# A change to a kernel

A Trainium2 kernel in raw Bass. Each change is traced through the code before it is run; then its result is given, and at the end why.

## The inputs

From the reference program:

~~~python
kernel_name = 'mk_gnn_resnorm_d2_gnn_r8_86a6dd'
~~~

The reference program's inputs, by name, type and shape:

~~~text
x: float32 [6250, 48]
src: int32 [200000]
dst: int32 [200000]
edge_attr_40: float32 [200000, 40]
edge_weight: float32 [200000]
node_type_119: int32 [6250]
node_vec: float32 [6250]
L1_gnn_W1: float32 [48, 40]
L1_gnn_b1: float32 [48]
L1_gnn_W2: float32 [48, 48]
L1_gnn_b2: float32 [48]
L1_gnn_emb: float32 [119, 32]
L1_gnn_adaptW: float32 [32, 32]
L1_gnn_gamma: float32 [48]
L1_gnn_beta: float32 [48]
~~~

## The kernel

This version passes the check below. Parts that the changes do not touch are left out, as marked.

~~~python
from contextlib import ExitStack, contextmanager
from math import pi
import concourse.bass as bass
from concourse import mybir
F32 = mybir.dt.float32
BF16 = mybir.dt.bfloat16
F16 = mybir.dt.float16
I32 = mybir.dt.int32
U32 = mybir.dt.uint32
ALU = mybir.AluOpType
ACT = mybir.ActivationFunctionType
AX = mybir.AxisListType.X
# ... lines 13 to 24 left out
def gnn(nc, x, src, dst, edge_attr, edge_weight, node_type, node_vec, W1, b1, W2, b2, emb, adaptW, gamma, beta, out):
# ... lines 26 to 37 left out
    with ExitStack() as ctx:
# ... lines 39 to 67 left out
        NWIN = 49
        PROP = 24
        W0 = NWIN - PROP
# ... lines 71 to 81 left out
        WT = 32
# ... lines 83 to 93 left out
        assert 2 * W0 == ND and FILLED < W0
# ... lines 95 to 272 left out
        def index_edges(pair_k, pair_b, zero, win, io_k, dst_sb, src_sb, ew, et, zt, s_edges, s_zt, s_zd, s_degT):
            with ExitStack() as c:
# ... lines 275 to 328 left out
                with nc.Block() as block:
# ... lines 330 to 371 left out
                    def _(pool):
# ... lines 373 to 383 left out
                        win.pool_start(pool)
# ... lines 385 to 515 left out
                            nc.vector.tensor_tensor(combo[:, :, :], dl[:, :, :], f_i[:, :, :], ALU.add).then_inc(s_pair, 1)
                            if 1 <= g < NG - 1:
                                types(g + 1)
                        nc.vector.drain().then_inc(s_deg, 1)
                        nc.vector.tensor_reduce(bad[:, 2:3], degp[:, :, :].rearrange("p c d -> p (c d)"), AX, ALU.add)
                        nc.vector.drain().then_inc(s_bad, 1)
                        dve.wait_ge(s_badT, 1)
                        nc.vector.tensor_reduce(flags[:, 2:3], bad_row[:, 0:2], AX, ALU.add)
                        nc.vector.tensor_scalar(flags[:, 0:1], bad_row[:, 2:3], float(E), None, ALU.not_equal)
        def edge_windows(c):
            CT = 8
            chunks = [(a, min(a + CT, WT)) for a in range(0, WT, CT)]
            pairs_of = lambda q: (chunks[q][1] - chunks[q][0]) // 2
            assert WT % CT == 0 and len(chunks) % 2 == 0
            MC = len(chunks)
            NW = 19
            kwin = sb("w_kwin", [P, WT], I32, c)
            cwin = sb("w_cwin", [P, WT], F32, c)
            attr = sb("w_attr", [P, WT, R], F32, c)
            attrT = sb("w_attrT", [2 * R, CT // 2, P], F32, c)
            hid = sb("w_hid", [2 * H + 1, CT // 2, P], F32, c)
            f_i = sb("w_fi", [P, 5, WT], I32, c)
            d_f = sb("w_df", [P, WT], F32, c)
            base_e = sb("w_basee", [P, WT], F32, c)
            same = sb("w_same", [P, WT], BF16, c)
            diag = sb("w_diag", [P, P], BF16, c)
            before = sb("w_before", [P, P], BF16, c)
            label = sb("w_label", [P, 1], F32, c)
            held = sb("w_held", [P, 1], F32, c)
            whole = sb("w_whole", [P, 1], F32, c)
            carry = sb("w_carry", [P, NB], F32, c)
            firsts = sb("w_firsts", [P, NB], F32, c)
            off_b = sb("w_offb", [P, NB], BF16, c)
            ahead = sb("w_ahead", [P, 1], F32, c)
            meta = sb("w_meta", [P, WT, 3], F32, c)
            inv = sb("w_inv", [P, WT], F32, c)
            sx = sb("w_sx", [P, WT], F32, c)
            sxb = sb("w_sxb", [P, WT], BF16, c)
            dcol = sb("w_dcol", [P, 1], F32, c)
            home = sb("w_home", [P, WT], F32, c)
            rcol = sb("w_rcol", [P, 1], F32, c)
            io_s = sb("w_ios", [P, NB, WT], BF16, c)
            cont = sb("w_cont", [P, NB, WT], BF16, c)
            go_on = sb("w_goon", [P, WT], BF16, c)
            oh = sb("w_oh", [P, NB, WT], BF16, c)
            run = sb("w_run", [P, NB, WT], BF16, c)
            tot = sb("w_tot", [P, NB], BF16, c)
            to_here = sb("w_tohere", [P, P], BF16, c)
            rk = sb("w_rk", [P, NB, WT], BF16, c)
            rank = sb("w_rank", [P, WT], F32, c)
            rmax = sb("w_rmax", [P, 1], F32, c)
            pos = sb("w_pos", [P, WT], F32, c)
            slot = sb("w_slot", [P, WT], U32, c)
            pay = sb("w_pay", [P, WT, PW], F32, c)
            pT = ps("w_pT", [P, 512], c=c)
            pH = ps("w_pH", [P, 512], c=c)
            pG = ps("w_pG", [P, 2, 512], c=c)
            pR = ps("w_pR", [P, 512], c=c)
            seed = dram("seed", [CT * P, 4])
            s_init, s_kf, s_win, s_attr = sem("w_init"), sem("w_kf"), sem("w_win"), sem("w_attr")
            s_T, s_aT, s_h, s_hid, s_g = sem("w_T"), sem("w_aT"), sem("w_h"), sem("w_hid"), sem("w_g")
            s_pay, s_free = sem("w_pay"), sem("w_free")
            s_sc = [sem(f"w_sc{q}") for q in range(MC)]
            s_diag, s_lab, s_tot, s_off, s_offb, s_ch = sem("w_diag"), sem("w_lab"), sem("w_tot"), sem("w_off"), sem("w_offb"), sem("w_ch")
            s_pe, s_pool, s_sp = sem("w_pe"), sem("w_pool"), sem("w_sp")
            last_n = chunks[-1][1] - chunks[-1][0]
            def load_keys(sp, w):
                at = sp.value_load(block_at[0:1, bass.ds(w, 1)], min_val=0, max_val=E - WE)
                sp.wait_ge(s_kf, w + 1)
                sp.sem_inc(s_sp, 1)
                sp.dma_start(kwin[:, :], keyT[bass.ds(at, WE)].rearrange("(p j) -> p j", p=P)).then_inc(s_win, 16)
                sp.dma_start(cwin[:, :], cwT[bass.ds(at, WE)].rearrange("(p j) -> p j", p=P)).then_inc(s_win, 16)
                return at
            def load_attr(sp, w, at):
                sp.wait_ge(s_T, w * MC + MC)
                sp.sem_inc(s_sp, 1)
                sp.dma_start(attr[:, :, :], edge_attr[bass.ds(at, WE), :].rearrange("(p j) f -> p j f", p=P)).then_inc(s_attr, 16)
            def pool_start(pool):
                pool.wait_ge(s_init, 1)
                for n in range(last_n):
                    pool.dma_start(seed[n * P:(n + 1) * P, :], ones[:, 0:4]).then_inc(s_sc[MC - 1], 16)
                pool.wait_ge(s_sc[MC - 1], 16 * last_n)
                pool.sem_inc(s_free, MC - 1)
            def scatter(pool, w, before_each=None):
                for q, (a, b) in enumerate(chunks):
                    pool.wait_ge(s_pay, w * MC + q + 3)
                    pool.sem_inc(s_pool, 1)
                    for t in range(a, b):
                        if before_each:
                            before_each(t)
                        pool.indirect_dma_start(slotT, bass.IndirectOffsetOnAxis(ap=slot[:, t:t + 1], axis=0), pay[:, t, :], None,
                                                bounds_check=SLOTS - 1, oob_is_err=False).then_inc(s_sc[q], 16)
                    v = (q - 1) % MC
                    n = 16 * (chunks[v][1] - chunks[v][0])
                    pool.wait_ge(s_sc[v], w * n + n)
                    pool.sem_inc(s_free, 1)
            def pool_end(pool):
                pool.wait_ge(s_sc[MC - 1], 16 * last_n * (NWIN + 1))
            def pe_start(pe):
                pe.sem_inc(s_T, MC)
                pe.sem_inc(s_h, 1)
                pe.sem_inc(s_g, 1)
            def transposes(pe, w, q):
                if q == 0:
                    pe.wait_ge(s_attr, w * 16 + 16)
                    pe.sem_inc(s_pe, 1)
                pe.wait_ge(s_aT, w * MC + q + 1)
                pe.sem_inc(s_pe, 1)
                for i in range(pairs_of(q)):
                    t = chunks[q][0] + 2 * i
                    x_ = nc.tensor.transpose(pT[0:2 * R, i * P:(i + 1) * P], attr[:, t:t + 2, :].rearrange("p t f -> p (t f)"), ident[:, :])
                x_.then_inc(s_T, 1)
            def hidden(pe, w, q):
                n = pairs_of(q)
                pe.wait_ge(s_aT, w * MC + q + 2)
                pe.wait_ge(s_hid, w * MC + q + 1)
                pe.sem_inc(s_pe, 1)
                nc.tensor.matmul(pH[0:2 * H, 0:n * P], w1T2[:, :],
                                 attrT[:, 0:n, :].rearrange("r t e -> r (t e)")).then_inc(s_h, 1)
            def gates(pe, w, q):
                pe.wait_ge(s_hid, w * MC + q + 2)
                pe.wait_ge(s_pay, w * MC + q + 1)
                pe.sem_inc(s_pe, 1)
                for i in range(pairs_of(q)):
                    x_ = nc.tensor.matmul(pG[:, q % 2, i * 2 * H:(i + 1) * 2 * H], hid[:, i, :], w2T2[:, :])
                x_.then_inc(s_g, 1)
            def pe_parts(pe, w, n):
                if 2 <= n < MC + 2:
                    gates(pe, w, n - 2)
                if 1 <= n < MC + 1:
                    hidden(pe, w, n - 1)
                if n < MC:
                    transposes(pe, w, n)
            def labels(pe, w):
                pe.wait_ge(s_diag, w + 1)
                nc.tensor.matmul(pR[:, P:2 * P], ones_w[:, :], diag[:, :]).then_inc(s_lab, 1)
            def offsets(pe, w):
                pe.wait_ge(s_tot, w + 1)
                nc.tensor.matmul(pR[:, 0:NB], before[:, :], tot[:, :]).then_inc(s_off, 1)
            def act_offsets(act, w):
                act.wait_ge(s_off, w + 1)
                nc.scalar.activation(off_b[:, :], pR[:, 0:NB], ACT.Copy).then_inc(s_offb, 1)
            def act_start(act):
                act.wait_ge(s_init, 1)
                nc.scalar.activation(hid[:, :, :].rearrange("h t e -> h (t e)"),
                                     ones[0:2 * H + 1, 0:1].to_broadcast([2 * H + 1, CT // 2 * P]), ACT.Copy).then_inc(s_hid, 1)
                act.wait_ge(s_hid, 1)
                act.sem_inc(s_aT, 1)
            def act_parts(act, w, n):
                if 1 <= n < MC + 1:
                    q = n - 1
                    m = pairs_of(q)
                    act.wait_ge(s_h, w * MC + q + 2)
                    act.wait_ge(s_g, w * MC + q + 1)
                    nc.scalar.activation(hid[0:2 * H, 0:m, :].rearrange("h t e -> h (t e)"), pH[0:2 * H, 0:m * P],
                                         ACT.Silu, bias=b1c2[:, :]).then_inc(s_hid, 1)
                if n < MC:
                    m = pairs_of(n)
                    act.wait_ge(s_T, w * MC + n + 1 + MC)
                    act.wait_ge(s_h, w * MC + n + 1)
                    nc.scalar.activation(attrT[:, 0:m, :].rearrange("r t e -> r (t e)"), pT[0:2 * R, 0:m * P],
                                         ACT.Copy).then_inc(s_aT, 1)
            def dve_start(dve):
                nc.vector.memset(pay[:, :, :], 0.0)
                nc.vector.memset(slot[:, :], 0)
                nc.vector.memset(go_on[:, :], 0.0)
                nc.vector.memset(dcol[:, :], 0.0)
                nc.vector.memset(rtop[:, :], 0.0)
                nc.vector.memset(dtop[:, :], 0.0)
                nc.vector.memset(held[:, :], -1.0)
                nc.vector.memset(carry[:, :], 0.0)
                nc.vector.tensor_scalar(to_here[:, :], above_b[:, :], last_p[:, :], None, ALU.add)
                nc.vector.drain().then_inc(s_init, 1)
                dve.sem_inc(s_kf, 1)
                dve.sem_inc(s_pay, 2)
            def window_chain(dve, w, done):
                chain = Chain(dve, s_ch, w * NW)
                chain.n = done
                return chain
            def fields(dve, w):
                step = window_chain(dve, w, 0)
                dve.wait_ge(s_win, w * 32 + 32)
                nc.vector.tensor_copy(meta[:, :, 0:1], cwin[:, :].unsqueeze(2))
                nc.vector.tensor_scalar(f_i[:, 1, :], kwin[:, :], 20, None, ALU.logical_shift_right)
                nc.vector.tensor_scalar(f_i[:, 0, :], kwin[:, :], 7, 63, ALU.logical_shift_right, ALU.bitwise_and)
                nc.vector.tensor_scalar(f_i[:, 2, :], kwin[:, :], P - 1, None, ALU.bitwise_and)
                step(nc.vector.tensor_scalar(f_i[:, 3, :], kwin[:, :], 13, P - 1, ALU.logical_shift_right, ALU.bitwise_and))
                dve.sem_inc(s_kf, 1)
                nc.vector.tensor_copy(rcol[:, :], repeated[:, bass.ds(w, 1)])
                nc.vector.tensor_scalar(f_i[:, 4, :], f_i[:, 1, :], float(-(-65536 // DG)), None, ALU.mult)
                step(nc.vector.tensor_copy(d_f[:, :], f_i[:, 1, :]))
                step(nc.vector.tensor_scalar(diag[:, :], ident_b[:, :], d_f[:, 0:1], None, ALU.mult))
                dve.sem_inc(s_diag, 1)
                nc.vector.tensor_tensor(label[:, :], held[:, :], d_f[:, WT - 1:WT], ALU.subtract)
                nc.vector.tensor_scalar(sx[:, :], f_i[:, 0, :], rcol[:, :], None, ALU.add)
                nc.vector.tensor_scalar(f_i[:, 4, :], f_i[:, 4, :], 16, None, ALU.logical_shift_right)
                nc.vector.tensor_tensor(go_on[:, 1:WT], d_f[:, 1:WT], d_f[:, 0:WT - 1], ALU.is_equal)
                nc.vector.tensor_scalar(same[:, :], d_f[:, :], d_f[:, 0:1], None, ALU.is_equal)
                step(nc.vector.tensor_tensor(ahead[:, :], d_f[:, WT - 1:WT], dcol[:, :], ALU.subtract))
                nc.vector.scalar_tensor_tensor(label[:, :], label[:, :], last_p[:, :], d_f[:, WT - 1:WT], ALU.mult, ALU.add)
                nc.vector.tensor_scalar(meta[:, :, 1:3], f_i[:, 2:4, :].rearrange("p c t -> p t c"), 1.0, None, ALU.add)
                nc.vector.tensor_copy(sxb[:, :], sx[:, :])
                nc.vector.scalar_tensor_tensor(base_e[:, :], f_i[:, 4, :], float(NB * DG * P - DG), d_f[:, :], ALU.mult, ALU.add)
                nc.vector.tensor_scalar(home[:, :], sx[:, :], HOME, -float(DG), ALU.mult, ALU.add)
                nc.vector.tensor_scalar(dcol[:, :], dcol[:, :], 1.0, None, ALU.add)
                nc.vector.tensor_tensor(dtop[:, :], dtop[:, :], ahead[:, :], ALU.max)
                step(nc.vector.tensor_copy(cont[:, :, :], go_on[:, :].unsqueeze(1).to_broadcast([P, NB, WT])))
                nc.vector.tensor_copy(held[:, :], d_f[:, WT - 1:WT])
                nc.vector.tensor_tensor(whole[:, :], d_f[:, 0:1], d_f[:, WT - 1:WT], ALU.is_equal)
                nc.vector.tensor_tensor(home[:, :], home[:, :], base_e[:, :], ALU.add)
                step(nc.vector.tensor_tensor(oh[:, :, :], io_s[:, :, :], sxb[:, :].unsqueeze(1).to_broadcast([P, NB, WT]), ALU.is_equal))
                assert step.n == 6
            def counts(dve, w):
                step = window_chain(dve, w, 6)
                flat = lambda a: a[:, :, :].rearrange("p s j -> p (s j)")
                step(nc.vector.tensor_tensor_scan(flat(run), flat(cont), flat(oh), 0.0, ALU.mult, ALU.add))
                dve.wait_ge(s_lab, w + 1)
                nc.vector.scalar_tensor_tensor(before[:, :], pR[:, P:2 * P], label[:, :], to_here[:, :], ALU.is_equal, ALU.mult)
                step(nc.vector.tensor_tensor(firsts[:, :], carry[:, :], run[:, :, WT - 1], ALU.subtract))
                step(nc.vector.scalar_tensor_tensor(tot[:, :], firsts[:, :], last_p[:, :], run[:, :, WT - 1], ALU.mult, ALU.add))
                dve.sem_inc(s_tot, 1)
                assert step.n == 9
            def ranks(dve, w, part):
                step = window_chain(dve, w, {1: 9, 2: 10, 3: 13}[part])
                if part == 1:
                    dve.wait_ge(s_offb, w + 1)
                    nc.vector.scalar_tensor_tensor(carry[:, :], off_b[:, :], whole[:, :], run[:, :, WT - 1], ALU.mult, ALU.add)
                    step(nc.vector.tensor_tensor(rk[:, :, :], off_b[:, :].unsqueeze(2).to_broadcast([P, NB, WT]),
                                                 same[:, :].unsqueeze(1).to_broadcast([P, NB, WT]), ALU.mult))
                if part == 2:
                    step(nc.vector.tensor_tensor(rk[:, :, :], rk[:, :, :], run[:, :, :], ALU.add))
                    step(nc.vector.tensor_tensor(rk[:, :, :], rk[:, :, :], oh[:, :, :], ALU.mult))
                    step(nc.vector.tensor_reduce(rank[:, :], rk[:, :, :].rearrange("p s j -> p j s"), AX, ALU.add))
                if part == 3:
                    nc.vector.tensor_reduce(rmax[:, :], rank[:, :], AX, ALU.max)
                    step(nc.vector.scalar_tensor_tensor(pos[:, :], rank[:, :], float(DG), home[:, :], ALU.mult, ALU.add))
                    step(nc.vector.tensor_tensor(rtop[:, :], rtop[:, :], rmax[:, :], ALU.max))
                    assert step.n == 15
            def rows_out(dve, w, q):
                a, b = chunks[q]
                step = window_chain(dve, w, 15 + q)
                dve.wait_ge(s_g, w * MC + q + 2)
                dve.wait_ge(s_free, w * MC + q + 1)
                nc.vector.tensor_copy(pay[:, a:b, H:PW], meta[:, a:b, :])
                nc.vector.tensor_copy(slot[:, a:b], pos[:, a:b])
                step(nc.vector.tensor_tensor(pay[:, a:b, 0:H], pG[:, q % 2, 0:(b - a) * H].rearrange("p (t f) -> p t f", f=H),
                                             meta[:, a:b, 0].unsqueeze(2).to_broadcast([P, b - a, H]), ALU.mult))
                dve.sem_inc(s_pay, 1)
            win = Windows()
            win.turns, win.chunks = MC + 2, MC
            win.io_s, win.rtop, win.dtop, win.pT = io_s, rtop, dtop, pT
            win.labels, win.act_offsets = labels, act_offsets
            win.pG, win.pR = pG, pR
            win.load_keys, win.load_attr = load_keys, load_attr
            win.pool_start, win.scatter, win.pool_end = pool_start, scatter, pool_end
            win.pe_start, win.pe_parts, win.offsets = pe_start, pe_parts, offsets
            win.act_start, win.act_parts = act_start, act_parts
            win.dve_start, win.fields, win.counts, win.ranks, win.rows_out = dve_start, fields, counts, ranks, rows_out
            return win
        def adjacency(win, pair_k, pair_b, zero, io_k, s_zd, s_degT):
            NBAT = 8
            PT = GB // NBAT
            OB = 8
            with ExitStack() as c:
                ohb = sb("ohb", [P, OB, PT, P], BF16, c)
                ohk = sb("ohk", [P, OB, PT, KG], BF16, c)
                adj = sb("adj", [P, 2, NB, P], BF16, c)
                pA = ps("pA", [P, 2, 512], c=c)
                s_clear, s_turn, s_poolgo = sem("a_clear"), sem("a_turn"), sem("a_poolgo")
                s_node = sem("a_node")
                s_oh, s_grp, s_ev = sem("a_oh"), sem("a_grp"), sem("a_ev")
                s_st = [sem("a_st0"), sem("a_st1")]
                with nc.Block() as block:
                    MARKS = 2 * NBAT
                    @block.sync
                    def _(sp):
                        at_zd = 16 * DG
                        with sp.Fori(0, FILLED) as w:
                            at_w = win.load_keys(sp, w)
                            win.load_attr(sp, w, at_w)
                            sp.wait_ge(s_zd, w * 32 + at_zd)
                            sp.sem_inc(s_clear, 1)
                            for n in range(2):
                                sp.dma_start(stretch(2 * w + DG + n), zero[:, :].unsqueeze(1)).then_inc(s_zd, 16)
                        sp.wait_ge(s_zd, 16 * (DG + 2 * FILLED))
                        sp.wait_ge(s_degT, 16)
                        node_in(sp, x_sb, x, s_node)
                        sp.dma_start(gb[:, 0, :], gamma.rearrange("(o n) -> o n", o=1).to_broadcast([P, H])).then_inc(s_node, 16)
                        sp.dma_start(gb[:, 1, :], beta.rearrange("(o n) -> o n", o=1).to_broadcast([P, H])).then_inc(s_node, 16)
                        with nc.allow_non_contiguous_dma(reason="a word per node"):
                            node_in(sp, mult.rearrange("p (b o) -> p b o", o=1), node_vec.rearrange("(n o) -> n o", o=1), s_node)
                            node_in(sp, z_sb.rearrange("p (b o) -> p b o", o=1), node_type.rearrange("(n o) -> n o", o=1), s_node)
                            sp.dma_start(deg[:, :], degT.rearrange("(b p) -> p b", p=P)).then_inc(s_degT, 16)
                        with sp.Fori(FILLED, W0) as w:
                            at_w = win.load_keys(sp, w)
                            win.load_attr(sp, w, at_w)
                            sp.sem_inc(s_clear, 1)
                        sp.wait_ge(s_degT, 32)
# ... lines 814 to 820 stand in the diff
                                pool.sem_inc(s_poolgo, 1)
                            win.scatter(pool, w, in_single)
                    @block.vector
                    def _(dve):
                        twos = lambda n: io_k[:, 0:n].rearrange("p (a t) -> p a t", t=2).unsqueeze(1).to_broadcast([P, PT, n // 2, 2])
                        def one_hots(D, b):
                            at = bass.ds(D * GB + b * PT, PT)
                            dve.wait_ge(s_grp, D * (2 * NBAT) + 2 * b + 2)
                            nc.vector.tensor_tensor(ohb[:, b % OB, :, :].rearrange("p q (a t) -> p q a t", t=2), twos(P),
                                                    pair_b[:, at, :].unsqueeze(2).to_broadcast([P, PT, P // 2, 2]), ALU.is_equal)
                            last = nc.vector.tensor_tensor(ohk[:, b % OB, :, :].rearrange("p q (a t) -> p q a t", t=2), twos(KG),
                                                           pair_k[:, at, :].unsqueeze(2).to_broadcast([P, PT, KG // 2, 2]), ALU.is_equal)
                            last.then_inc(s_oh, 1)
                        with dve.Fori(0, W0) as w:
                            for turn in range(MARKS):
                                one_hots(2 * w + turn // NBAT, turn % NBAT)
                                if turn == 0:
                                    win.fields(dve, w)
                                if turn == 3:
                                    win.counts(dve, w)
                                if 8 <= turn < 11:
                                    win.ranks(dve, w, turn - 7)
                                if 11 <= turn < 15:
                                    win.rows_out(dve, w, turn - 11)
                    @block.tensor
                    def _(pe):
                        pe.sem_inc(s_grp, 2 * OB)
                        def batch(D, b):
                            pe.wait_ge(s_oh, D * NBAT + b + 1)
                            pe.sem_inc(s_turn, 1)
                            for g in range(2):
                                n = 2 * b + g
                                pe.wait_ge(s_ev, D * (2 * NBAT) + n + 1)
                                for j in range(PT // 2):
                                    m = nc.tensor.matmul(pA[:, n % 2, j * KG:(j + 1) * KG], ohb[:, b % OB, g * (PT // 2) + j, :],
                                                         ohk[:, b % OB, g * (PT // 2) + j, :])
                                m.then_inc(s_grp, 1)
                        with pe.Fori(0, W0) as w:
                            for turn in range(MARKS):
                                batch(2 * w + turn // NBAT, turn % NBAT)
                                if turn % 2 and turn // 2 < win.turns:
                                    win.pe_parts(pe, w, turn // 2)
                                if turn == 0:
                                    win.labels(pe, w)
                                if turn == 4:
                                    win.offsets(pe, w)
                        pe.sem_inc(s_turn, 2 * MARKS)
                    @block.scalar
                    def _(act):
                        for u in range(2):
                            act.dma_start(adjT[u, :, 0:P], zero[:, 0:P // 2].bitcast(BF16)).then_inc(s_st[u], 16)
                        act.sem_inc(s_ev, 2)
                        def block_out(D, u, it, parts):
                            for n in range(2 * NBAT):
                                act.wait_ge(s_grp, D * (2 * NBAT) + n + 1 + 2 * OB)
                                if n == 0:
                                    act.wait_ge(s_st[u], it * 16 + 16)
                                nc.scalar.activation(adj[:, u, :, n * PT:(n + 1) * PT].rearrange("p s (j d) -> p s j d", d=GR),
                                                     pA[:, n % 2, 0:PT // 2 * KG].rearrange("p (j s d) -> p s j d", s=NB, d=GR), ACT.Copy).then_inc(s_ev, 1)
                                if n % 2:
                                    parts(n // 2)
                            act.wait_ge(s_ev, D * (2 * NBAT) + 2 * NBAT + 2)
                            act.dma_start(adjT[bass.ds(D, 1), :, :].rearrange("o p f -> p (o f)"),
                                          adj[:, u, :, :].rearrange("p s d -> p (s d)")).then_inc(s_st[u], 16)
                        with act.Fori(0, W0) as w:
                            for u in range(2):
                                def parts(b):
                                    turn = u * NBAT + b
                                    if turn % 2 and turn // 2 < win.turns:
                                        win.act_parts(act, w, turn // 2)
                                    if turn == 4:
                                        win.act_offsets(act, w)
                                block_out(2 * w + u, u, w, parts)
                        for u in range(2):
                            act.wait_ge(s_st[u], 16 * (ND // 2 + 1))
        def split(dve, parts, rest, step):
            step(nc.vector.tensor_scalar(parts[0], rest, 1.0, None, ALU.mult))
            step(nc.vector.tensor_tensor(rest, rest, parts[0], ALU.subtract))
            step(nc.vector.tensor_scalar(parts[1], rest, 1.0, None, ALU.mult))
            step(nc.vector.tensor_tensor(parts[2], rest, parts[1], ALU.subtract))
        def layer_norm_parts(name, t, tmp):
            s_var, s_std = sem(name + "_var"), sem(name + "_std")
            wide = lambda a: a[:, :].unsqueeze(2).to_broadcast([P, NB, H])
            def vector(dve):
                nc.vector.tensor_reduce(s1[:, :], t, AX, ALU.add)
                nc.vector.drain()
                nc.vector.tensor_scalar(s1[:, :], s1[:, :], 1.0 / H, None, ALU.mult)
                nc.vector.drain()
                nc.vector.tensor_tensor(t, t, wide(s1), ALU.subtract)
                nc.vector.drain()
                nc.vector.tensor_tensor(tmp, t, t, ALU.mult)
                nc.vector.drain()
                nc.vector.tensor_reduce(s2[:, :], tmp, AX, ALU.add).then_inc(s_var, 1)
                dve.wait_ge(s_std, 1)
                nc.vector.reciprocal(s2[:, :], s1[:, :])
                nc.vector.drain()
                nc.vector.tensor_tensor(t, t, wide(s2), ALU.mult)
                nc.vector.drain()
            def scalar(act):
                act.wait_ge(s_var, 1)
                nc.scalar.activation(s1[:, :], s2[:, :], ACT.Sqrt, bias=epsc[:, :], scale=1.0 / H).then_inc(s_std, 1)
            return vector, scalar
        def propagate(win, h_all):
            MD = 5
            NM = ND // MD
            assert NM * STEPS // 2 == PROP + 1 and NM % 2 == 0
            halves = [(0, 3), (3, 5)]
            H3 = 3 * H
            with ExitStack() as c:
                adj = sb("p_adj", [P, MD, NB * P], BF16, c)
                parts = sb("p_parts", [P, NB, 3, H], BF16, c)
                nparts = sb("p_nparts", [P, ND, 3, H], BF16, c)
                g_all = sb("p_g", [P, ND, H], F32, c)
                dinv = sb("p_dinv", [P, ND], F32, c)
                dinv02 = sb("p_dinv02", [P, ND], F32, c)
                root = sb("p_root", [P, ND], F32, c)
                rest = sb("p_rest", [P, 3, H], F32, c)
                acc = sb("p_acc", [P, 3, H], F32, c)
                pL = ps("pL", [P, 2, 512], c=c)
                s_dv, s_ds = sem("p_dv"), sem("p_ds")
                s_A = [sem(f"p_A{q}") for q in range(MD)]
                s_pz = sem("p_pz")
                s_upd = [sem("p_upd0"), sem("p_upd1")]
                s_gp = sem("p_gp")
                s_ch, s_gone, s_spgo = sem("p_ch"), sem("p_gone"), sem("p_spgo")
                wide = lambda a, n: a.unsqueeze(2).to_broadcast([P, n, H])
                NCH = 18
                TURNS0 = 4
                cuts = ((0, 13), (13, 25), (25, 37), (37, NB))
                TURN = 2 * MD * len(cuts)
                s_turn, s_spgo2 = sem("p_turn"), sem("p_poolgo")
                def iterations(eng, body, before=None, after=None):
                    half = NM // 2
                    def turns(k, m2, w):
                        for v in range(2):
                            body(k * NM + 2 * m2 + v, (2 * m2 + v) * MD, v, w)
                    with eng.Fori(0, STEPS - 1) as k:
                        if before:
                            before(k)
                        with eng.Fori(0, half) as m2:
                            turns(k, m2, k * half + m2 + W0)
                        if after:
                            after(k)
                    if before:
                        before(STEPS - 1)
                    with eng.Fori(0, half - 1) as m2:
                        turns(STEPS - 1, m2, m2 + ((STEPS - 1) * half + W0))
                    turns(STEPS - 1, half - 1, None)
                with nc.Block() as block:
                    @block.sync
                    def _(sp):
                        def body(it, D, v, w):
                            for q in range(MD):
                                sp.wait_ge(s_pz, it * MD + q + 1)
                                sp.sem_inc(s_spgo, 1)
                                sp.dma_start(adj[:, q, :], adjT[bass.ds(D + q, 1), :, :].rearrange("o p f -> p (o f)")).then_inc(s_A[q], 16)
                                if w is not None and v == 0 and q == 0:
                                    at = win.load_keys(sp, w)
                                    win.load_attr(sp, w, at)
# ... lines 980 to 985 stand in the diff
                                pool.sem_inc(s_spgo2, 1)
                            win.scatter(pool, w, in_step)
                        win.pool_end(pool)
                    @block.tensor
                    def _(pe):
                        pe.sem_inc(s_pz, MD)
                        def before(k):
                            pe.wait_ge(s_gp, k + 1)
                            pe.sem_inc(s_gone, 1)
                        def body(it, D, v, w):
                            piece = 0
                            for q in range(MD):
                                half = 0 if q < halves[0][1] else 1
                                o = q - halves[half][0]
                                pe.wait_ge(s_A[q], it * 16 + 16)
                                if o == 0:
                                    pe.wait_ge(s_upd[half], it + 1)
                                for a, b in cuts:
                                    pe.sem_inc(s_turn, 1)
                                    for n in range(a, b):
                                        x_ = nc.tensor.matmul(pL[:, half, o * H3:(o + 1) * H3], adj[:, q, n * P:(n + 1) * P],
                                                              parts[:, n, :, :].rearrange("p t f -> p (t f)"), start=n == 0, stop=n == NB - 1)
                                    if b == NB:
                                        x_.then_inc(s_pz, 1)
                                    if w is not None and piece % 5 == 0 and piece // 5 < TURNS0:
                                        turn = piece // 5 + v * TURNS0
                                        if turn < win.turns:
                                            win.pe_parts(pe, w, turn)
                                    if w is not None and v == 0 and piece == 3:
                                        win.labels(pe, w)
                                    if w is not None and v == 0 and piece == 10:
                                        win.offsets(pe, w)
                                    piece += 1
                        iterations(pe, body, before=before)
                    @block.scalar
                    def _(act):
                        act.wait_ge(s_dv, 1)
                        nc.scalar.activation(root[:, :], root[:, :], ACT.Sqrt).then_inc(s_ds, 1)
                        with act.Fori(W0, NWIN) as w:
                            for turn in range(win.turns):
                                win.act_parts(act, w, turn)
                                if turn == 2:
                                    win.act_offsets(act, w)
                    @block.vector
                    def _(dve):
                        nc.vector.tensor_scalar(root[:, :], deg[:, :], 1.0, None, ALU.add).then_inc(s_dv, 1)
                        nc.vector.memset(g_all[:, ND - 1, :], 0.0)
                        dve.wait_ge(s_ds, 1)
                        nc.vector.reciprocal(dinv[:, :], root[:, :])
                        nc.vector.drain()
                        nc.vector.tensor_scalar(dinv02[:, :], dinv[:, :], 1.0 - ALPHA, None, ALU.mult)
                        nc.vector.tensor_tensor(g_all[:, 0:NB, :], x_sb[:, :, :], wide(dinv[:, 0:NB], NB), ALU.mult)
                        nc.vector.drain()
                        nc.vector.tensor_copy(h_all[:, :, :], g_all[:, :, :])
                        nc.vector.drain()
                        split(dve, [parts[:, :, t, :] for t in range(3)], h_all[:, 0:NB, :], lambda i: nc.vector.drain())
                        nc.vector.drain().then_inc(s_gp, 1)
                        dve.sem_inc(s_upd[0], 1)
                        dve.sem_inc(s_upd[1], 1)
                        def update(it, D, step, half):
                            a, b = halves[half]
                            n = b - a
                            at = bass.ds(D + a, n)
                            dve.wait_ge(s_pz, it * MD + b + MD)
                            step(nc.vector.tensor_reduce(acc[:, 0:n, :], pL[:, half, 0:n * H3].rearrange("p (d t f) -> p d f t", t=3, f=H), AX, ALU.add))
                            dve.sem_inc(s_upd[half], 1)
                            step(nc.vector.tensor_tensor(acc[:, 0:n, :], acc[:, 0:n, :], g_all[:, at, :], ALU.add))
                            step(nc.vector.tensor_tensor(acc[:, 0:n, :], acc[:, 0:n, :], wide(dinv02[:, at], n), ALU.mult))
                            step(nc.vector.scalar_tensor_tensor(h_all[:, at, :], x_all[:, at, :], ALPHA, acc[:, 0:n, :], ALU.mult, ALU.add))
                            step(nc.vector.tensor_tensor(rest[:, 0:n, :], h_all[:, at, :], wide(dinv[:, at], n), ALU.mult))
                            nc.vector.tensor_scalar(g_all[:, at, :], rest[:, 0:n, :], 1.0, None, ALU.mult)
                            split(dve, [nparts[:, at, t, :] for t in range(3)], rest[:, 0:n, :], step)
                        def body(it, D, v, w):
                            step = Chain(dve, s_ch, it * NCH)
                            if w is None:
                                update(it, D, step, 0)
                            elif v == 0:
                                win.fields(dve, w)
                                win.counts(dve, w)
                                for part in (1, 2, 3):
# ... lines 1066 to 1080 left out
        def convolve(agg, dst_h, h_all, spare):
            with ExitStack() as c:
# ... lines 1083 to 1134 left out
                def source_blocks(eng, body):
                    for k in range(UN * NCK):
                        body(0, k, k, False)
                    with eng.Fori(1, TRI) as it:
# ... lines 1139 to 1149 left out
                with nc.Block() as block:
                    @block.sync
                    def _(sp):
# ... lines 1153 to 1183 left out
                        with sp.Fori(0, TRI) as it:
# ... lines 1185 to 1520 left out
        def general_path():
            with ExitStack() as c:
# ... lines 1523 to 1542 left out
                def add_pass(name, table, W, key, other, messages):
                    s_free = sem(name + "_free")
# ... lines 1545 to 1557 left out
                    with nc.Block() as block:
                        @block.gpsimd
                        def _(pool):
                            pool.sem_inc(s_free, 1)
                            with pool.Fori(0, ST) as t:
# ... lines 1563 to 1576 left out
                                pool.sem_inc(s_free, 1)
                        @block.vector
                        def _(dve):
                            with dve.Fori(0, ST) as t:
                                step = Chain(dve, s_v, t * NV)
                                dve.wait_ge(s_free, t + 1)
# ... lines 1583 to 1609 left out
                        def _(pe):
                            with pe.Fori(0, ST) as t:
# ... lines 1612 to 1625 left out
                        if messages:
                            @block.sync
                            def _(sp):
                                tiles = edge_attr.rearrange("(p j) f -> p j f", p=SP_)
                                with sp.Fori(0, ST) as t:
                                    sp.wait_ge(s_free, t + 1)
                                    sp.dma_start(attr[:, :], tiles[:, bass.ds(t, 1), :].rearrange("p o f -> p (o f)")).then_inc(s_attr, 16)
                            @block.scalar
                            def _(act):
                                nc.scalar.activation(hid[:, :], ones[0:H + 1, 0:SP_], ACT.Copy).then_inc(s_hc, 1)
                                act.wait_ge(s_hc, 1)
                                with act.Fori(0, ST) as t:
# ... lines 1638 to 1677 left out
                with nc.Fori(0, STEPS):
# ... lines 1679 to 1720 left out
~~~

## The check

Each version is built for the chip and then run in the instruction-level simulator with its race detector on. The run must end, and the outputs must be finite and agree with the reference within bounds. A version can fail by a data race, a semaphore race, a deadlock, NaN or inf, wrong values, a read of memory that it has not written, or a refusal by the build. The simulator fills memory that was never written with NaN and refuses most reads of bytes that still belong to an earlier tile.

## Change 1, to the kernel above

~~~diff
--- before.py
+++ after.py
@@ -814,7 +814,7 @@
                         sp.wait_ge(s_node, 16 * 8)
                     @block.gpsimd
                     def _(pool):
-                        with pool.Fori(0, W0) as w:
+                        with pool.Fori(0, W0 - 1) as w:
                             pool.wait_ge(s_clear, w + 1)
                             def in_single(t):
                                 pool.wait_ge(s_turn, w * MARKS + (10 + t * MARKS // WT))
@@ -980,6 +980,7 @@
                         iterations(sp, body)
                     @block.gpsimd
                     def _(pool):
+                        win.scatter(pool, W0 - 1)
                         with pool.Fori(W0, NWIN) as w:
                             def in_step(t):
                                 pool.wait_ge(s_turn, (w - W0) * TURN + (17 + t * TURN // WT))
~~~

### Trace

1. Hunk one shortens the Pool loop of the adjacency block from `pool.Fori(0, W0)` to `pool.Fori(0, W0 - 1)`. This touches the waits on `s_clear` and `s_turn`, the incs of `s_poolgo`, and through `win.scatter` the semaphores `s_pay`, `s_sc[q]`, `s_free` and `s_pool`, plus `slot`, `pay` and `slotT`. Hunk two adds `win.scatter(pool, W0 - 1)` at the head of the Pool program in the block of `propagate`, with no `before_each`. The window number passed is the Python integer 24.

2. Constants. `NWIN = 49` and `PROP = 24` give `W0 = 25`, so the DVE, PE and ACT loops in adjacency still run w = 0..24. Pool now runs w = 0..23 there. `WT = 32` and `CT = 8` give `MC = 4` chunks of 8 columns, and `last_n = 8`.

3. Is the payload semaphore consistent? `dve_start` adds 2 to `s_pay`, and each `rows_out(w, q)` adds 1. After `rows_out(w, q)` the value is 4w + q + 3, exactly what `scatter` waits for. For w = 24, q = 0 the wait is 99, met by `rows_out(24, 0)`. The moved scatter's number is therefore right.

4. The reverse direction is `s_free`. `pool_start` waits for the eight seed DMAs (`s_sc[3]` at 128) and does `pool.sem_inc(s_free, MC - 1)`, giving 3. Each `scatter(w)` adds 1 per chunk, so 4 per window. `rows_out(w, q)` does `dve.wait_ge(s_free, w * MC + q + 1)`.

5. First window, w = 0. `rows_out` waits for 1, 2, 3, 4. The start value 3 serves q = 0..2. The value 4 comes from `scatter(0)` at q = 0, where v = (0 - 1) % 4 = 3 and the wait is `s_sc[3] >= 128`, already met by the seeds. So chunk 3 of a window always needs Pool to have begun that same window's scatter.

6. Middle window, w = 12. Before its scatter `s_free` is 3 + 48 = 51. `rows_out(12, 0..2)` need 49, 50, 51, and `rows_out(12, 3)` needs 52, given by `scatter(12)` at q = 0. Pool still runs that in the loop, so this window is served.

7. Last adjacency window, w = 24. After Pool's final trip, w = 23, `s_free` is 3 + 24 * 4 = 99. `rows_out(24, 0..2)` need 97, 98 and 99 and pass. `rows_out(24, 3)`, called at turn 14 through `win.rows_out(dve, w, turn - 11)`, needs 24 * 4 + 3 + 1 = 100. Nothing left in the adjacency Pool program increments `s_free`; the increment that makes 100 is now in `scatter(pool, 24)` of the next block.

8. Could Pool reach the next block while DVE is still in this one? The code of `propagate` answers. Its SP reads `adjT` into `p_adj` after only `s_pz`, which its own PE raises by `MD` at its start, yet `adjT` is written by ACT DMAs in adjacency whose `s_st` only ACT waits on. Its DVE reads `deg` and `x_sb` with no wait, though their DMAs are awaited only on SP through `s_degT` and `s_node`. That design is ordered only if the engines are joined between the two blocks. So Pool is held at the end of adjacency until DVE, PE and ACT finish.

9. The join closes a cycle. DVE waits for `s_free` 100, which Pool issues after the join, and the join needs DVE. DVE also never issues the one-hots of turn 15, so PE stops at `s_oh` 400 in batch(49, 7), and ACT stops on `s_grp`. No timing avoids it, since 99 is a fixed total.

10. Do the other removed waits matter? `s_clear` is only a counter wait whose later increments remain on SP. `s_turn` is fed by PE without any wait on Pool. `s_sc[3]` would reach 128 * 25 after window 23, seeds included, and the moved scatter's q = 0 wait for v = 3 is 24 * 128 + 128 = 3200, already met. These close by arithmetic.

11. New operands: `slot` and `pay` are the same window tensors, and Pool touches only SBUF and DRAM, so legality holds. The indirect DMA is unchanged in form, and `s_pool` receives the same increments, only later.

12. Weighing: the missing count at `rows_out(24, 3)` is met before the propagate block starts, on every schedule. Any ordering question about the later scatter is never reached. The forecast is a hang in window 24, with DVE waiting for `s_free` at 100 while it stands at 99.

Verdict before the run: it deadlocks (chance of passing: 3 in 100).

### Result

The version deadlocked.

~~~text
DeadlockException: Deadlock detected!
simulate(): machine quiescent with 9 timeline(s) still parked — deadlock:
  Core 0: PL waits for ACT, ACT waits for PE, PE waits for DVE, DVE waits for PL.
  The program has branches, so an instruction said to be still to come may never run.
  Core 0: PL is stuck at I-2359 (EventSemaphore): barrier_Pool_Activation_PE_DVE_SP_gather (Sem96) is 1 and must be >= 4. ACT I-2350 (Drain) would add 1, but comes 9 instructions after I-2330, where ACT is stuck; 154 more instructions would add to it.
  Core 0: ACT is stuck at I-2330 (Activation, kernel.py:878): a_grp (Sem138) is 814 and must be >= 815. PE I-1752 (Matmult, kernel.py:855) adds 1 on each pass of its loop, and PE is stuck in that loop at I-2113; 31 more instructions would add to it.
  Core 0: PE is stuck at I-2113 (EventSemaphore, just before kernel.py:855): a_oh (Sem137) is 399 and must be >= 400. DVE I-1346 (TensorTensor, kernel.py:831) adds 1 on each pass of its loop, and DVE is stuck in that loop at I-1704; 15 more instructions would add to it.
  Core 0: DVE is stuck at I-1704 (TensorCopy, kernel.py:759): w_free (Sem110) is 99 and must be >= 100. PL I-2782 (EventSemaphore, just before kernel.py:606) would add 1, but comes 28 instructions after I-2359, w
~~~

## Trying a fix

Step 7 found this fault and step 9 its cycle: w_free is 99 where rows_out(24, 3) needs 100, and PL is at the barrier gather, held at 1 of 4. The repair must supply that one increment before the join, guarded by s_sc[3], and not count it twice.

~~~diff
--- before.py
+++ after.py
@@ -597,5 +597,10 @@
                 pool.wait_ge(s_sc[MC - 1], 16 * last_n)
                 pool.sem_inc(s_free, MC - 1)
-            def scatter(pool, w, before_each=None):
+            def reclaim(pool, w, q):
+                v = (q - 1) % MC
+                n = 16 * (chunks[v][1] - chunks[v][0])
+                pool.wait_ge(s_sc[v], w * n + n)
+                pool.sem_inc(s_free, 1)
+            def scatter(pool, w, before_each=None, reclaimed=0):
                 for q, (a, b) in enumerate(chunks):
                     pool.wait_ge(s_pay, w * MC + q + 3)
@@ -606,8 +611,6 @@
                         pool.indirect_dma_start(slotT, bass.IndirectOffsetOnAxis(ap=slot[:, t:t + 1], axis=0), pay[:, t, :], None,
                                                 bounds_check=SLOTS - 1, oob_is_err=False).then_inc(s_sc[q], 16)
-                    v = (q - 1) % MC
-                    n = 16 * (chunks[v][1] - chunks[v][0])
-                    pool.wait_ge(s_sc[v], w * n + n)
-                    pool.sem_inc(s_free, 1)
+                    if q >= reclaimed:
+                        reclaim(pool, w, q)
             def pool_end(pool):
                 pool.wait_ge(s_sc[MC - 1], 16 * last_n * (NWIN + 1))
@@ -769,4 +772,5 @@
             win.load_keys, win.load_attr = load_keys, load_attr
             win.pool_start, win.scatter, win.pool_end = pool_start, scatter, pool_end
+            win.reclaim = reclaim
             win.pe_start, win.pe_parts, win.offsets = pe_start, pe_parts, offsets
             win.act_start, win.act_parts = act_start, act_parts
@@ -821,4 +825,5 @@
                                 pool.sem_inc(s_poolgo, 1)
                             win.scatter(pool, w, in_single)
+                        win.reclaim(pool, W0 - 1, 0)
                     @block.vector
                     def _(dve):
@@ -981,5 +986,5 @@
                     @block.gpsimd
                     def _(pool):
-                        win.scatter(pool, W0 - 1)
+                        win.scatter(pool, W0 - 1, reclaimed=1)
                         with pool.Fori(W0, NWIN) as w:
                             def in_step(t):
~~~

Pool waits for s_sc[3] at 3200, which the seeds and windows 0 to 23 supply, and raises s_free to 100 before the join. The moved scatter then adds 3, reaching 103, so rows_out(25, 0) still needs its chunk 1 to reach 101. All 32 scatters of window 24 stay moved. The small risks are a left-out Windows class that refuses a new attribute, and an ordering fault in propagate that the deadlock hid. Chance of passing: 90 in 100.

The patched version passed the check.

The run confirms that `s_free` reaches 100 before the join and that window 24's 32 scatters may follow it; it was not run on a chip. The feared attribute refusal, a guess about the left-out `Windows` class, did not occur. The patch cures the fault. Pool must see window 23's last chunk land before it leaves the first block, which `rows_out(24, 3)` needs in any case before it rewrites that chunk. No other printed place needs mending.

## Why change 1 failed

The rule is that a wait is met only by increments that do not themselves depend on that wait having passed, so one behind the block's barrier cannot serve a wait in front of it. It comes from the code's counts and the barrier in the message. Before the change, `scatter(24)` at q = 0 gave the count inside the block.

A chip would hang too (not run): the hang page of the Trainium skill lists unsatisfiable semaphore waits as a cause.

The trace in hindsight. The forecast was right. Steps 7 and 9 decided it, and both hold. Step 10 calls `s_clear` "only a counter wait", which is too weak: in its first loop SP raises it after `sp.wait_ge(s_zd, w * 32 + at_zd)`, so it also holds the scatter behind earlier zero fills. Dropping it for window 24 is harmless because SP waits for all of `s_zd` before the block ends. Recounted: the `s_pay` wait of 99 in step 3 and `s_sc[3]` = 128 + 24·128 = 3200 in step 10 both hold. Step 8 inferred the join from unguarded reads of `adjT`, `deg` and `x_sb`; that inference is now settled by the barrier on which Pool is stuck. Step 10's "without any wait on Pool" holds only for direct waits, since PE depends on Pool through `s_oh` and DVE. The ordering question that step 12 left unreached was reached by the patched version, which keeps the late scatter and passed the check.

To carry over. When work is moved past a block boundary, count every semaphore increment that moves with it, and check that no engine still inside the earlier block needs one of them before the block's closing barrier.
